# Mixture-of-experts phase: splitting the next block's preparation into stages spread over the current block's expert loop on the tensor, scalar and vector engines

A Trainium2 kernel in raw Bass, reviewed for correctness before it was run.

## The reference

~~~python
import numpy as np
import jax
import jax.numpy as jnp
def _softmax(x, axis=-1):
    return jax.nn.softmax(x, axis=axis)
def _gelu(x):
    return jax.nn.gelu(x, approximate=True)
def _silu(x):
    return jax.nn.silu(x)
def _sigmoid(x):
    return jax.nn.sigmoid(x)
def _layernorm(x, axis=-1, eps=1e-05):
    m = jnp.mean(x, axis=axis, keepdims=True)
    v = jnp.var(x, axis=axis, keepdims=True)
    return (x - m) / jnp.sqrt(v + eps)
def _scatter_add(tgt, idx, src, axis=0):
    return tgt.at[idx].add(src)
def _segment_sum(src, seg, n):
    return jax.ops.segment_sum(src, seg, n)
kernel_name = 'mk_seq_preln_d1_jaxref_r8_fcbb38'
def setup_inputs(seed: int=0):
    np.random.seed(seed)
    _w = jnp.asarray
    def _L0_attn_setup():
        import jax, jax.numpy as jnp
        import numpy as np
        B, N, DIM = (2, 256, 128)
        HEADS, DHEAD = (16, 64)
        GNN_DEPTH = 2
        EPS = 1e-05
        def layer_norm(x, gamma):
            mu = jnp.mean(x, axis=-1, keepdims=True)
            var = jnp.var(x, axis=-1, keepdims=True)
            return (x - mu) / jnp.sqrt(var + EPS) * gamma
        key = jax.random.key(seed)
        ks = jax.random.split(key, 12)
        hd = HEADS * DHEAD
        s = lambda fan: 1.0 / np.sqrt(fan)
        return {'x': jax.random.normal(ks[0], (B, N, DIM), dtype=jnp.float32), 'gamma_in': jnp.ones((DIM,), dtype=jnp.float32), 'Wq': jax.random.normal(ks[1], (DIM, hd), dtype=jnp.float32) * s(DIM), 'Wk': jax.random.normal(ks[2], (DIM, hd), dtype=jnp.float32) * s(DIM), 'Wv': jax.random.normal(ks[3], (DIM, hd), dtype=jnp.float32) * s(DIM), 'gnn_w': jax.random.normal(ks[4], (GNN_DEPTH, DHEAD, DHEAD), dtype=jnp.float32) * s(DHEAD), 'gnn_b': jnp.zeros((GNN_DEPTH, DHEAD), dtype=jnp.float32), 'lin_w': jax.random.normal(ks[5], (DHEAD, DHEAD), dtype=jnp.float32) * s(DHEAD), 'lin_b': jnp.zeros((DHEAD,), dtype=jnp.float32), 'Wo': jax.random.normal(ks[6], (hd, DIM), dtype=jnp.float32) * s(hd), 'gamma_out': jnp.ones((DIM,), dtype=jnp.float32)}
    _L0_attn_in = _L0_attn_setup()
    def _L0_ffn_setup():
        import jax, jax.numpy as jnp
        import numpy as np
        DIM = 128
        HID = 352
        E = 8
        TOP_K = 2
        EPS = 1e-06
        def _rmsnorm(x, w):
            var = jnp.mean(jnp.square(x), axis=-1, keepdims=True)
            return x * jax.lax.rsqrt(var + EPS) * w
        key = jax.random.key(seed)
        ks = jax.random.split(key, 5)
        x = jax.random.normal(ks[0], (4, 256, DIM), dtype=jnp.float32)
        norm_weight = jnp.ones((DIM,), dtype=jnp.float32)
        router_weight = jax.random.normal(ks[1], (E, DIM), dtype=jnp.float32) * 0.02
        gate_up_weight = jax.random.normal(ks[2], (E, 2 * HID, DIM), dtype=jnp.float32) * (0.02 / np.sqrt(E))
        down_weight = jax.random.normal(ks[3], (E, DIM, HID), dtype=jnp.float32) * (0.02 / np.sqrt(E))
        residual_alpha = jnp.float32(1.0)
        return {'x': x, 'norm_weight': norm_weight, 'router_weight': router_weight, 'gate_up_weight': gate_up_weight, 'down_weight': down_weight, 'residual_alpha': residual_alpha}
    _L0_ffn_in = _L0_ffn_setup()
    _d = {'L0_attn_x': _L0_attn_in['x'], 'L0_attn_gamma_in': _L0_attn_in['gamma_in'], 'L0_attn_Wq': _L0_attn_in['Wq'], 'L0_attn_Wk': _L0_attn_in['Wk'], 'L0_attn_Wv': _L0_attn_in['Wv'], 'L0_attn_gnn_w': _L0_attn_in['gnn_w'], 'L0_attn_gnn_b': _L0_attn_in['gnn_b'], 'L0_attn_lin_w': _L0_attn_in['lin_w'], 'L0_attn_lin_b': _L0_attn_in['lin_b'], 'L0_attn_Wo': _L0_attn_in['Wo'], 'L0_attn_gamma_out': _L0_attn_in['gamma_out'], 'L0_ffn_norm_weight': _L0_ffn_in['norm_weight'], 'L0_ffn_router_weight': _L0_ffn_in['router_weight'], 'L0_ffn_gate_up_weight': _L0_ffn_in['gate_up_weight'], 'L0_ffn_down_weight': _L0_ffn_in['down_weight'], 'L0_ffn_residual_alpha': _L0_ffn_in['residual_alpha']}
    _x0 = _d['L0_attn_x']
    _d['L0_attn_x'] = jax.random.normal(jax.random.fold_in(jax.random.key(seed), 1), (16, 256, 128), dtype=_x0.dtype)
    del _x0
    return _d
def reference(L0_attn_x, L0_attn_gamma_in, L0_attn_Wq, L0_attn_Wk, L0_attn_Wv, L0_attn_gnn_w, L0_attn_gnn_b, L0_attn_lin_w, L0_attn_lin_b, L0_attn_Wo, L0_attn_gamma_out, L0_ffn_norm_weight, L0_ffn_router_weight, L0_ffn_gate_up_weight, L0_ffn_down_weight, L0_ffn_residual_alpha):
    def _L0_attn_ref(x, gamma_in, Wq, Wk, Wv, gnn_w, gnn_b, lin_w, lin_b, Wo, gamma_out):
        import jax, jax.numpy as jnp
        import numpy as np
        B, N, DIM = (2, 256, 128)
        HEADS, DHEAD = (16, 64)
        GNN_DEPTH = 2
        EPS = 1e-05
        def layer_norm(x, gamma):
            mu = jnp.mean(x, axis=-1, keepdims=True)
            var = jnp.var(x, axis=-1, keepdims=True)
            return (x - mu) / jnp.sqrt(var + EPS) * gamma
        b, n, _ = x.shape
        scale = DHEAD ** (-0.5)
        xn = layer_norm(x, gamma_in)
        q = (xn @ Wq).reshape(b, n, HEADS, DHEAD).transpose(0, 2, 1, 3) * scale
        k = (xn @ Wk).reshape(b, n, HEADS, DHEAD).transpose(0, 2, 1, 3)
        v = (xn @ Wv).reshape(b, n, HEADS, DHEAD).transpose(0, 2, 1, 3)
        sim = jnp.einsum('bhid,bhjd->bhij', q, k)
        mask_value = -jnp.finfo(sim.dtype).max
        causal_mask = jnp.triu(jnp.ones((n, n), dtype=bool), k=1)
        sim = jnp.where(causal_mask, mask_value, sim)
        attn = jax.nn.softmax(sim.astype(jnp.float32), axis=-1)
        out = jnp.einsum('bhij,bhjd->bhid', attn, v)
        adj = attn.reshape(b * HEADS, n, n)
        adj = jnp.clip(adj + jnp.eye(n, dtype=adj.dtype), 0.0, 1.0)
        deg = jnp.sum(adj, axis=-1, keepdims=True)
        feats = v.reshape(b * HEADS, n, DHEAD)
        for l in range(GNN_DEPTH):
            h = feats @ gnn_w[l] + gnn_b[l]
            h = jnp.einsum('bij,bjd->bid', adj, h) / deg
            feats = jax.nn.gelu(h + feats, approximate=False)
        gnn_out = feats @ lin_w + lin_b
        out = out + gnn_out.reshape(b, HEADS, n, DHEAD)
        out = out.transpose(0, 2, 1, 3).reshape(b, n, HEADS * DHEAD)
        return layer_norm(out @ Wo, gamma_out)
    def _L0_ffn_ref(x, norm_weight, router_weight, gate_up_weight, down_weight, residual_alpha):
        import jax, jax.numpy as jnp
        import numpy as np
        DIM = 128
        HID = 352
        E = 8
        TOP_K = 2
        EPS = 1e-06
        def _rmsnorm(x, w):
            var = jnp.mean(jnp.square(x), axis=-1, keepdims=True)
            return x * jax.lax.rsqrt(var + EPS) * w
        normed = _rmsnorm(x, norm_weight)
        logits = jnp.einsum('bsd,ed->bse', normed, router_weight)
        probs = jax.nn.softmax(logits, axis=-1)
        topk_w, topk_idx = jax.lax.top_k(probs, TOP_K)
        topk_w = topk_w / jnp.sum(topk_w, axis=-1, keepdims=True)
        combine = jnp.sum(jax.nn.one_hot(topk_idx, E, dtype=normed.dtype) * topk_w[..., None], axis=-2)
        moe_out = jnp.zeros_like(x)
        for e in range(E):
            gu = jnp.einsum('bsd,hd->bsh', normed, gate_up_weight[e])
            gate, up = (gu[..., :HID], gu[..., HID:])
            hidden = jax.nn.silu(gate) * up
            out_e = jnp.einsum('bsh,dh->bsd', hidden, down_weight[e])
            moe_out = moe_out + combine[..., e, None] * out_e
        alpha = jnp.clip(residual_alpha, -0.5, 2.0)
        return x + alpha * moe_out
    x = L0_attn_x
    x = x + _L0_attn_ref(_layernorm(x, axis=-1), L0_attn_gamma_in, L0_attn_Wq, L0_attn_Wk, L0_attn_Wv, L0_attn_gnn_w, L0_attn_gnn_b, L0_attn_lin_w, L0_attn_lin_b, L0_attn_Wo, L0_attn_gamma_out)
    x = x + _L0_ffn_ref(_layernorm(x, axis=-1), L0_ffn_norm_weight, L0_ffn_router_weight, L0_ffn_gate_up_weight, L0_ffn_down_weight, L0_ffn_residual_alpha)
    return x
_drawn_inputs = setup_inputs
def setup_inputs(seed=0):
    import zlib
    import numpy as np
    out = dict(_drawn_inputs(seed))
    spreads = {'L0_attn_gamma_in': (1.0, 0.2),
     'L0_attn_gnn_b': (0.0, 0.1),
     'L0_attn_lin_b': (0.0, 0.1),
     'L0_attn_gamma_out': (1.0, 0.2),
     'L0_ffn_norm_weight': (1.0, 0.6)}
    factors = {'L0_ffn_router_weight': 8.0, 'L0_ffn_gate_up_weight': 8.0, 'L0_ffn_down_weight': 8.0}
    for name, (base, spread) in spreads.items():
        noise = np.random.default_rng([zlib.crc32(name.encode()), seed]).standard_normal(out[name].shape)
        drawn = base * np.exp(spread * noise) if base else spread * noise
        out[name] = jnp.asarray(drawn.astype(out[name].dtype))
    for name, factor in factors.items():
        out[name] = (out[name] * factor).astype(out[name].dtype)
    return out
~~~

## The kernel before

This version deadlocked:

~~~text
DeadlockException: Deadlock detected!
simulate(): machine quiescent with 37 timeline(s) still parked — deadlock:
  core 0 I-1983: parked on DeviceAcquire { device: Engine { engine: PE, component: WAIT_STAGE }, role: OTHER, parts: DeviceParts { mask: 65535, mode: 0 } }
  core 0 I-1983: parked on SemWait { wait: SyncWait { sync_type: semaphore, id: 163, ant_name: Some("d_h"), wait_mode: sem_ge_imm, wait_value: Some(16), wait_reg: None }, receive_overhead_ns: 29 }
  core 0 I-1984: parked on DeviceAcquire { device: Engine { engine: PE, component: WAIT_STAGE }, role: OTHER, parts: DeviceParts { mask: 65535, mode: 0 } }
  core 0 I-1985: parked on DeviceAcquire { device: Engine { engine: PE, component: WAIT_STAGE }, role: OTHER, parts: DeviceParts { mask: 65535, mode: 0 } }
  core 0 I-1987: parked on DeviceAcquire { device: Engine { engine: PE, component: WAIT_STAGE }, role: OTHER, parts: DeviceParts { mask: 65535, mode: 0 } }
  core 0 I-1988: parked on DeviceAcquire { device: Engine { engine: PE, component: WAIT_STAGE }, role: OTHER, parts: DeviceParts { mask: 65535, mode: 0 } }
  core 0 I-1989: parked on DeviceAcquire { device: Engine { engine: PE, component: WAIT_STAGE }, role: OTHER, parts: DeviceParts { mask: 65535, mode: 0 } }
  core 0 I-1990: parked on DeviceAcquire { device: Engine { engine: PE, component: WAIT_STAGE }, role: OTHER, parts: DeviceParts { mask: 65535, mode: 0 } }
[cut]
~~~

Parts that the change does not touch are left out, as marked.

~~~python
from contextlib import ExitStack
import concourse.bass as bass
from concourse import mybir
P = 128
BATCHES, TOKENS, DIM = 16, 256, 128
HEADS, DHEAD = 16, 64
PAIRS = HEADS // 2
TILES = TOKENS // P
HD = HEADS * DHEAD
ALL = BATCHES * TOKENS
EXPERTS, HID = 8, 352
BLOCK = 512
BLOCKS, BT = ALL // BLOCK, BLOCK // P
CHUNKS = [(c, min(P, HID - c)) for c in range(0, HID, P)]
NC = len(CHUNKS)
EPS_LN, EPS_RMS = 1e-5, 1e-6
MASKED = -3.0e38
SCALE = DHEAD ** -0.5
f32, f32r, bf16, u32 = mybir.dt.float32, mybir.dt.float32r, mybir.dt.bfloat16, mybir.dt.uint32
ALU = mybir.AluOpType
ACT = mybir.ActivationFunctionType
X = mybir.AxisListType.X
class Signal:
    def __init__(self, sem, per):
        self.sem, self.per = sem, per
    def wait(self, engine, turn, k):
        engine.wait_ge(self.sem, turn * self.per + k)
def build_program(nc, x, wq, wk, wv, wvT, gnn_w, gnn_b, lin_wT, lin_b, wo, gamma_in, gamma_out,
# ... lines 29 to 31 left out
    def sb(name, shape, dt=f32, where=ctx):
        return where.enter_context(nc.sbuf_tensor(name, shape, dt))
    def sem(name):
        return ctx.enter_context(nc.semaphore(name))
    with ctx:
        bank = [ctx.enter_context(nc.psum_tensor(f"bank{i}", [P, 512], f32)) for i in range(8)]
# ... lines 38 to 102 left out
        gu_lo = sb("gu_lo", [P, EXPERTS, 2 * HID], f32r)
        dn = sb("dn", [P, EXPERTS, NC, DIM])
        zt_hi = sb("zt_hi", [P, ALL], f32r)
        zt_lo = sb("zt_lo", [P, ALL], f32r)
# ... lines 107 to 125 left out
        sg = sb("sg", [P, 2, BLOCK])
        hT = sb("hT", [P, 2, NC, BLOCK])
        acc = sb("acc", [P, 2, BT, DIM])
        w_x0, w_x, w_w, w_small = sem("w_x0"), sem("w_x"), sem("w_w"), sem("w_small")
# ... lines 130 to 161 left out
        k_gu = sem("k_gu")
        s_gt = Signal(sem("s_gt"), EXPERTS * NC)
        s_up = Signal(sem("s_up"), EXPERTS * NC)
        a_sg = Signal(sem("a_sg"), EXPERTS * NC)
        d_h = Signal(sem("d_h"), EXPERTS * NC)
        s_dn = Signal(sem("s_dn"), EXPERTS)
        d_acc = Signal(sem("d_acc"), EXPERTS)
        o_out = [Signal(sem(f"o_out{i}"), 16) for i in range(2)]
        def xt(t):
            return slice(t * P, (t + 1) * P)
        def tokens(b):
            return bass.ds(b * TILES, TILES)
        block = ctx.enter_context(nc.Block())
        @block.sync
        def _(sp):
            xv = x.rearrange("(t p) d -> p t d", p=P)
            sp.dma_start(x_all[:, 0:TILES, :], xv[:, 0:TILES, :]).then_inc(w_x0, 16)
            for dst, src in ((gin[:, :], gamma_in), (normw[:, :], norm_w), (rtT[:, :], routerT),
                             (gout[:, :], gamma_out.to_broadcast([P, DIM])),
                             (alph[:, :], alpha.to_broadcast([P, 1]))):
                sp.dma_start(dst, src).then_inc(w_small, 16)
            for n, w in enumerate((wq, wk, wv)):
                sp.dma_start(raw[:, n, :], w).then_inc(w_w, 16)
            sp.dma_start(wvt[:, :, :], wvT.rearrange("(g p) d -> p g d", p=P)).then_inc(w_w, 16)
            sp.dma_start(wo_sb[:, :, :], wo.rearrange("(g p) d -> p g d", p=P)).then_inc(w_w, 16)
            sp.wait_ge(k_pool, 1)
            for h in range(2):
                at_ = slice(h * DHEAD, (h + 1) * DHEAD)
                for l in range(2):
                    sp.dma_start(gw[at_, l, at_], gnn_w[l]).then_inc(w_small, 16)
                    sp.dma_start(gb[at_, l:l + 1], gnn_b[l:l + 1, :].rearrange("o d -> d o")).then_inc(w_small, 16)
                sp.dma_start(linT[at_, at_], lin_wT).then_inc(w_small, 16)
                sp.dma_start(lb[at_, :], lin_b).then_inc(w_small, 16)
            sp.dma_start(x_all[:, TILES:, :], xv[:, TILES:, :]).then_inc(w_x, 16)
            d_y.wait(sp, BATCHES - 1, 1)
            for e in range(EXPERTS):
                if e >= 2:
                    sp.wait_ge(k_gu, 2 * (e - 1))
                sp.dma_start(raw_gu[:, e % 2, :], guT[e]).then_inc(w_gu[e % 2], 16)
                for c, (at_, n) in enumerate(CHUNKS):
                    sp.dma_start(dn[0:n, e, c, :], downT[e, at_:at_ + n, :]).then_inc(w_dn[e], 16)
            ov = out.rearrange("(k t p) d -> k p t d", p=P, t=BT)
            with sp.Fori(0, BLOCKS // 2) as i:
                for half_ in range(2):
                    k = i * 2 + half_
                    d_acc.wait(sp, k, EXPERTS)
                    sp.dma_start(ov[bass.ds(k, 1), :, :, :].rearrange("o p t d -> p (o t) d"),
                                 acc[:, half_, :, :]).then_inc(o_out[half_].sem, 16)
            for done in o_out:
                done.wait(sp, BLOCKS // 2, 0)
        SMALL_ALL = 17 * 16
        POWERS = (3, 9, 13)
        NORMED, GAP, ROUTED = 14, 18, 24
        @block.gpsimd
        def _(pool):
            nc.gpsimd.memset(gw[:, :, :], 0.0)
            nc.gpsimd.memset(linT[:, :], 0.0).then_inc(k_pool, 1)
            nc.gpsimd.memset(half[:, :], -0.5)
            nc.gpsimd.memset(ident[:, :], 0.0)
            nc.gpsimd.memset(idw[:, :], 0.0)
            nc.gpsimd.memset(maskf[:, :], 0.0)
            nc.gpsimd.memset(kT[:, :, :, :], 0.0).then_inc(k_pool, 1)
            pool.wait_ge(k_pool, 2)
            for m in (ident[:, :], idw[:, P:2 * P]):
                nc.gpsimd.affine_select(out=m, in_=m, compare_op=ALU.not_equal, fill=1.0,
                                        base=0, pattern=[[-1, P]], channel_multiplier=1)
            nc.gpsimd.affine_select(out=maskf[:, :], in_=maskf[:, :], compare_op=ALU.is_ge, fill=MASKED,
                                    base=0, pattern=[[-1, P]], channel_multiplier=1).then_inc(k_pool, 1)
            def deviation(b, step, d_step):
                d_ln.wait(pool, b, d_step)
                nc.gpsimd.tensor_tensor(rstd[:, :], ve[:, :], half[:, 0:TILES], ALU.pow).then_inc(p_ln.sem, 1)
            def graph(b, n):
                s = n % 3
                d_w.wait(pool, b, n + 1)
                nc.gpsimd.tensor_tensor(ea[:, s], ea[:, s],
                                        wgt[:, s, 0:2].unsqueeze(2).to_broadcast([P, 2, P]), ALU.mult)
                nc.gpsimd.tensor_tensor(eb[:, s], eb[:, s],
                                        wgt[:, s, 2:4].unsqueeze(2).to_broadcast([P, 2, 2 * P]),
                                        ALU.mult).then_inc(p_g.sem, 1)
                nc.gpsimd.tensor_tensor(deg[:, s], den[:, s, :].unsqueeze(2).to_broadcast([P, 4, DHEAD]),
                                        rs[:, s, :].unsqueeze(2).to_broadcast([P, 4, DHEAD]),
                                        ALU.mult).then_inc(p_deg.sem, 1)
            deviation(0, 0, 3)
            deviation(0, 1, 7)
            for n in range(PAIRS):
                graph(0, n)
            with pool.Fori(0, BATCHES - 1) as b:
                deviation(b + 1, 0, 3)
                deviation(b + 1, 1, 7)
                for n in range(PAIRS):
                    graph(b + 1, n)
            def prepare(k):
                for i, step in enumerate(POWERS):
                    d_st.wait(pool, k, step)
                    nc.gpsimd.tensor_tensor(rs4[:, :], ve4[:, :], half[:, :], ALU.pow).then_inc(p_st.sem, 1)
            d_y.wait(pool, BATCHES - 1, 1)
            nc.gpsimd.iota(iot[:, :], pattern=[[1, EXPERTS]], base=0, channel_multiplier=0,
                           allow_small_or_imprecise_dtypes=True).then_inc(k_pool, 1)
            prepare(0)
            with pool.Fori(0, BLOCKS - 1) as k:
                prepare(k + 1)
        @block.tensor
        def _(pe):
# ... lines 265 to 369 left out
            def phase1(b, before):
                queries_keys(b, 0)
                for n in range(PAIRS + 2):
# ... lines 373 to 378 left out
                    if n >= 2:
                        differences(b, n - 2)
                        degrees(b, n - 2)
                    if n == 1 and before is not None:
                        output_natural(before)
            def layer1(b, n):
# ... lines 385 to 408 left out
            def output_part(b, n):
                if n == 0:
                    d_a.wait(pe, b, PAIRS)
                product(bank[7][:, 0:TOKENS], wo_sb[:, n, :], aT[:, n, :], False, False)
                a_f2.wait(pe, b, n + 1)
                mm = product(bank[7][:, 0:TOKENS], lwo[:, n, :], f2T[:, n % 2, :], False, n == PAIRS - 1)
                if n == PAIRS - 1:
                    mm.then_inc(s_y.sem, 1)
            def phase2(b, before, after):
                if before is not None:
                    d_y.wait(pe, before, 1)
                output_start(b)
                for n in range(PAIRS + 3):
                    if n < PAIRS:
                        layer1(b, n)
                    if 0 <= n - 1 < PAIRS:
                        layer2_in(b, n - 1)
                    if 0 <= n - 2 < PAIRS:
                        layer2(b, n - 2)
                    if 0 <= n - 3 < PAIRS:
                        output_part(b, n - 3)
                    if after is not None:
                        if n == 7:
                            d_a.wait(pe, b, PAIRS)
                            x_transposed(after)
                        if n == 9:
                            a_f1.wait(pe, b, PAIRS)
                            values(after, 0)
                            values(after, 1)
                        if n == 10:
                            values(after, 2)
                            values(after, 3)
            prepare_weights()
            x_transposed(0)
            pe.wait_ge(k_dve, 8)
            for c in range(4):
                values(0, c)
            phase1(0, None)
            with pe.Fori(0, BATCHES - 2) as b:
                phase2(b, None, b + 1)
                phase1(b + 1, b)
            phase2(BATCHES - 2, None, BATCHES - 1)
            phase1(BATCHES - 1, BATCHES - 2)
            phase2(BATCHES - 1, None, None)
            output_natural(BATCHES - 1)
            def prepare(k):
                d_st.wait(pe, k, NORMED)
                for t in range(BT):
                    mm = nc.tensor.transpose(bank[6][:, xt(t)], z4[:, t, :], ident[:, :])
                mm.then_inc(s_zt.sem, 1)
                a_zt.wait(pe, k, 1)
                for t in range(BT):
                    mm = product(bank[7][:, t * EXPERTS:(t + 1) * EXPERTS], zT[:, xt(t)], rtT[:, :], True, True)
                mm.then_inc(s_lg.sem, 1)
            def gate_up(k, e, c):
                i = e * NC + c
                at_, n = CHUNKS[c]
                for part, o, done in ((0, bank[i % 2], s_gt), (1, bank[2 + i % 2], s_up)):
                    cols = slice(part * HID + at_, part * HID + at_ + n)
                    if part == 0 and i >= 2:
                        a_sg.wait(pe, k, i - 1)
                    if part == 1 and i >= 2:
                        d_h.wait(pe, k, i - 1)
                    now = bass.ds(k * BLOCK, BLOCK)
                    product3(o[0:n, :], gu_hi[:, e, cols], gu_lo[:, e, cols],
                             zt_hi[:, now], zt_lo[:, now]).then_inc(done.sem, 1)
            def down(k, e):
                d_h.wait(pe, k, (e + 1) * NC)
                if e >= 2:
                    d_acc.wait(pe, k, e - 1)
                for t in range(BT):
                    for c, (_, n) in enumerate(CHUNKS):
                        mm = product(bank[4 + e % 2][:, xt(t)], hT[0:n, e % 2, c, xt(t)], dn[0:n, e, c, :],
                                     c == 0, c == NC - 1)
                mm.then_inc(s_dn.sem, 1)
            def experts(k, first, after):
                a_zt.wait(pe, k, 1)
                d_zl.wait(pe, k, 1)
                for e in range(EXPERTS):
                    if first:
                        pe.wait_ge(k_gu, 2 * (e + 1))
                        pe.wait_ge(w_dn[e], 16 * NC)
                    for c in range(NC):
                        gate_up(k, e, c)
                        if c == 0 and e >= 1:
                            down(k, e - 1)
                    if e == 5 and after is not None:
                        prepare(after)
                down(k, EXPERTS - 1)
            prepare(0)
            experts(0, True, 1)
            with pe.Fori(1, BLOCKS - 1) as k:
                experts(k, False, k + 1)
            experts(BLOCKS - 1, False, None)
        @block.scalar
        def _(act):
            def copy(o, i, **more):
                return nc.scalar.activation(o, i, ACT.Copy, **more)
            def prepare_weights():
                act.wait_ge(k_pe, 2)
                copy(lwo[:, 0:4, :], bank[2][:, :].rearrange("p (g n) -> p g n", g=4))
                copy(lwo[:, 4:8, :], bank[3][:, :].rearrange("p (g n) -> p g n", g=4))
                act.wait_ge(k_pe, 3)
                copy(yb[:, :], bank[5][:, 0:1]).then_inc(k_act, 1)
            def x_high(b, earlier):
                s_xt.wait(act, b, 1)
                if earlier is not None:
                    s_f1.wait(act, earlier, PAIRS)
                copy(xt_hi[:, :], bank[6][:, 0:TOKENS], scale=gin[:, :]).then_inc(a_xt.sem, 1)
            def values(b, c):
                s_v.wait(act, b, c + 1)
                t, h = c // 2, c % 2
                copy(vnat[:, t, h * 512:(h + 1) * 512], bank[c % 2][:, :]).then_inc(a_v.sem, 1)
            def queries_keys(b, n):
                s_qk.wait(act, b, n + 1)
                copy(qT[:, n % 2, :], bank[0][:, 0:TOKENS])
                for a in range(2):
                    rows = slice(a * DHEAD, (a + 1) * DHEAD)
                    done = copy(kT[rows, n % 2, a, :], bank[0][rows, TOKENS:], scale=SCALE)
                done.then_inc(a_qk.sem, 1)
            def exps(b, n, t):
                d_max.wait(act, b, 2 * n + 1 + t)
                s, width = n % 3, (t + 1) * P
                e = eb if t else ea
                for a in range(2):
                    i = 2 * t + a
                    done = nc.scalar.activation(e[:, s, a, :], bank[1 + t][:, a * width:(a + 1) * width], ACT.Exp,
                                                bias=nmax[:, s, i:i + 1], accum_out=ssum[:, s, i:i + 1])
                done.then_inc(a_exp.sem, 1)
            def graph(b, n):
                s_t.wait(act, b, n + 1)
                copy(gt0[:, n, :, :], bank[3][:, :].rearrange("p (a i) -> p a i", a=2))
                copy(gt1[:, n, :, :], bank[4][:, 0:2 * P].rearrange("p (a i) -> p a i", a=2)).then_inc(a_gt.sem, 1)
# ... lines 542 to 546 left out
                for n in range(PAIRS + 2):
                    if n < PAIRS:
                        exps(b, n, 0)
                    if n >= 2:
                        graph(b, n - 2)
                    if n < PAIRS:
                        exps(b, n, 1)
                    if n + 1 < PAIRS:
                        queries_keys(b, n + 1)
                    if n >= 2:
                        differences(b, n - 2)
            def gelu1(b, n):
                s_f1.wait(act, b, n + 1)
                nc.scalar.activation(f1T[:, n % 4, :], bank[n % 2][:, 0:TOKENS], ACT.Gelu,
                                     bias=gb[:, 0:1]).then_inc(a_f1.sem, 1)
            def gelu2(b, n):
                d_z2.wait(act, b, n + 1)
                nc.scalar.activation(f2T[:, n % 2, :], z2[:, n % 2, :], ACT.Gelu,
                                     bias=gb[:, 1:2]).then_inc(a_f2.sem, 1)
            def phase2(b, after):
                for n in range(PAIRS + 3):
                    if n < PAIRS:
                        gelu1(b, n)
                    if 0 <= n - 2 < PAIRS:
                        gelu2(b, n - 2)
                    if after is not None and n == 8:
                        x_high(after, b)
                if after is not None:
                    for c in range(4):
                        values(after, c)
            act.wait_ge(w_small, SMALL_ALL)
            act.wait_ge(k_pool, 2)
            prepare_weights()
            x_high(0, None)
            for c in range(4):
                values(0, c)
            phase1(0)
            with act.Fori(0, BATCHES - 2) as b:
                phase2(b, b + 1)
                phase1(b + 1)
            phase2(BATCHES - 2, BATCHES - 1)
            phase1(BATCHES - 1)
            phase2(BATCHES - 1, None)
            def prepare(k):
                s_zt.wait(act, k, 1)
                copy(zT[:, :], bank[6][:, :], scale=normw[:, :]).then_inc(a_zt.sem, 1)
                d_st.wait(act, k, GAP)
                nc.scalar.activation(th[:, :], gap[:, :], ACT.Tanh, scale=0.5).then_inc(a_th.sem, 1)
            def experts(k, after):
                for i in range(EXPERTS * NC):
                    n = CHUNKS[i % NC][1]
                    s_gt.wait(act, k, i + 1)
                    if i >= 2:
                        d_h.wait(act, k, i - 1)
                    nc.scalar.activation(sg[0:n, i % 2, :], bank[i % 2][0:n, :], ACT.Silu).then_inc(a_sg.sem, 1)
                    if after is not None and i == 6 * NC:
                        prepare(after)
            prepare(0)
            with act.Fori(0, BLOCKS - 1) as k:
                experts(k, k + 1)
            experts(BLOCKS - 1, None)
        @block.vector
        def _(dve):
            V = nc.vector
            def split(hi, lo, src, sign=1.0):
                return V.tensor_scalar(hi, src, sign, None, ALU.mult), lo
            def prepare_weights():
                dve.wait_ge(k_pool, 3)
                V.tensor_copy(ident_bf[:, :], ident[:, :])
                for a in range(2):
                    V.tensor_copy(mask[:, a, :], maskf[:, :])
                dve.wait_ge(w_small, SMALL_ALL)
                V.tensor_tensor(gwi[:, :], gw[:, 0, :], ident[:, :], ALU.add).then_inc(k_dve, 1)
                dve.wait_ge(w_w, 5 * 16)
                V.tensor_copy(v_hi[:, :], raw[:, 2, :])
                for n in range(2):
                    V.tensor_copy(w_hi[:, n, :], raw[:, n, :])
                V.tensor_scalar(w_hi[:, 2, :], raw[:, 2, :], -1.0, None, ALU.mult).then_inc(k_dve, 1)
                dve.wait_ge(k_dve, 2)
                V.tensor_tensor(v_lo[:, :], raw[:, 2, :], v_hi[:, :].bitcast(f32), ALU.subtract)
                for n in range(2):
                    V.tensor_tensor(w_lo[:, n, :], raw[:, n, :], w_hi[:, n, :].bitcast(f32), ALU.subtract)
                V.scalar_tensor_tensor(w_lo[:, 2, :], raw[:, 2, :], -1.0, w_hi[:, 2, :].bitcast(f32),
                                       ALU.mult, ALU.subtract).then_inc(k_dve, 1)
                dve.wait_ge(k_pe, 1)
                for h in range(2):
                    V.tensor_copy(mv_hi[:, h * 512:(h + 1) * 512], bank[h][:, :]).then_inc(k_dve, 1)
                dve.wait_ge(k_dve, 5)
                for h in range(2):
                    cols = slice(h * 512, (h + 1) * 512)
                    V.tensor_tensor(mv_lo[:, cols], bank[h][:, :], mv_hi[:, cols].bitcast(f32),
                                    ALU.subtract)
                dve.wait_ge(k_pe, 3)
                V.tensor_copy(cy_hi[:, :], bank[4][:, 0:P]).then_inc(k_dve, 1)
                dve.wait_ge(k_dve, 6)
                V.tensor_tensor(cy_lo[:, :], bank[4][:, 0:P], cy_hi[:, :].bitcast(f32),
                                ALU.subtract).then_inc(k_dve, 1)
                dve.wait_ge(k_act, 1)
                dve.wait_ge(k_dve, 7)
                V.tensor_copy(rs[:, 0, 0:1], gin[:, :]).then_inc(k_dve, 1)
            def wait_ahead(signal, turn, k):
# ... lines 648 to 718 left out
            def phase1(b, before):
                if before is not None:
                    output_bias(before)
                for n in range(PAIRS + 3):
# ... lines 723 to 726 left out
                    if 0 <= n - 3 < PAIRS:
                        attended(b, n - 3)
                    if n == 2 and before is not None:
                        output_kept(before)
            def layer2_in(b, n):
                s_g1.wait(dve, b, n + 1)
                V.tensor_copy(g1[:, n % 2, :, :],
                              bank[2 + n % 2][:, 0:TOKENS].rearrange("p (t d) -> p t d", t=TILES)).then_inc(d_g1.sem, 1)
            def layer2_out(b, n):
                s_h2.wait(dve, b, n + 1)
                V.tensor_tensor(z2[:, n % 2, :], bank[4 + n % 2][:, 0:TOKENS], f1T[:, n % 4, :],
                                ALU.add).then_inc(d_z2.sem, 1)
            def phase2(b, after):
                for n in range(PAIRS + 2):
                    if 0 <= n - 1 < PAIRS:
                        layer2_in(b, n - 1)
                    if 0 <= n - 2 < PAIRS:
                        layer2_out(b, n - 2)
                    if after is not None:
                        norm_step(after, n)
                        if n == 9:
                            x_low(after)
            dve.wait_ge(w_x0, 16)
            for i in range(6):
                norm_step(0, i)
            prepare_weights()
            x_low(0)
            phase1(0, None)
            dve.wait_ge(w_x, 16)
            with dve.Fori(0, BATCHES - 2) as b:
                phase2(b, b + 1)
                phase1(b + 1, b)
            phase2(BATCHES - 2, BATCHES - 1)
            phase1(BATCHES - 1, BATCHES - 2)
            phase2(BATCHES - 1, None)
            output_bias(BATCHES - 1)
            output_kept(BATCHES - 1)
            def split_gate_up(e):
                dve.wait_ge(w_gu[e % 2], 16 * (e // 2 + 1))
                V.tensor_copy(gu_hi[:, e, :], raw_gu[:, e % 2, :]).then_inc(k_gu, 1)
                dve.wait_ge(k_gu, 2 * e + 1)
                V.tensor_tensor(gu_lo[:, e, :], raw_gu[:, e % 2, :], gu_hi[:, e, :].bitcast(f32),
                                ALU.subtract).then_inc(k_gu, 1)
            class Steps:
                def __init__(self, k):
                    self.k, self.n = k, 0
                def done(self, ins):
                    self.n += 1
                    ins.then_inc(d_st.sem, 1)
                def ready(self):
                    d_st.wait(dve, self.k, self.n)
                def ready_ahead(self):
                    wait_ahead(d_st, self.k, self.n)
            def prepare(k):
                s = Steps(k)
                now = bass.ds(k * BT, BT)
                y, x1 = y_all[:, now, :], x_all[:, now, :]
                def tile(whole, t):
                    return whole[:, bass.ds(k * BT + t, 1), :].rearrange("p o d -> p (o d)")
                def moments(src):
                    if s.n:
                        s.ready_ahead()
                    for t in range(BT):
                        last = V.bn_stats(st4[:, t, :], src(t))
                    s.done(last)
                    s.ready_ahead()
                    for t in range(BT):
                        last = V.bn_aggr(mv4[:, t, :], st4[:, t, :])
                    s.done(last)
                    s.ready()
                    s.done(V.tensor_scalar(ve4[:, :], mv4[:, :, 1], EPS_LN, None, ALU.add))
                moments(lambda t: tile(y_all, t))
                p_st.wait(dve, k, 1)
                for t in range(BT):
                    last = V.tensor_scalar(t4[:, t, :], tile(y_all, t), mv4[:, t, 0:1], rs4[:, t:t + 1],
                                           ALU.subtract, ALU.mult)
                s.done(last)
                s.ready()
                s.done(V.tensor_tensor(t4[:, :, :], t4[:, :, :],
                                       gout[:, :].unsqueeze(1).to_broadcast([P, BT, DIM]), ALU.mult))
                s.ready()
                s.done(V.tensor_tensor(x1, x1, t4[:, :, :], ALU.add))
                moments(lambda t: tile(x_all, t))
                p_st.wait(dve, k, 2)
                for t in range(BT):
                    last = V.tensor_scalar(t4[:, t, :], tile(x_all, t), mv4[:, t, 0:1], rs4[:, t:t + 1],
                                           ALU.subtract, ALU.mult)
                s.done(last)
                s.ready()
                s.done(V.tensor_tensor(x1, x1, t4[:, :, :], ALU.add))
                for t in range(BT):
                    last = V.scalar_tensor_tensor(sq4[:, t, :], t4[:, t, :], 1.0, t4[:, t, :], ALU.mult,
                                                  ALU.mult, accum_out=ss4[:, t:t + 1])
                s.done(last)
                s.ready()
                s.done(V.tensor_scalar(ve4[:, :], ss4[:, :], 1.0 / DIM, EPS_RMS, ALU.mult, ALU.add))
                p_st.wait(dve, k, 3)
                for t in range(BT):
                    last = V.tensor_scalar(z4[:, t, :], t4[:, t, :], rs4[:, t:t + 1], None, ALU.mult)
                s.done(last)
                a_zt.wait(dve, k, 1)
                s.ready()
                s.done(V.tensor_copy(zt_hi[:, bass.ds(k * BLOCK, BLOCK)], zT[:, :]))
                s.ready()
                V.tensor_tensor(zt_lo[:, bass.ds(k * BLOCK, BLOCK)], zT[:, :],
                                zt_hi[:, bass.ds(k * BLOCK, BLOCK)].bitcast(f32), ALU.subtract).then_inc(d_zl.sem, 1)
                s_lg.wait(dve, k, 1)
                s.done(V.tensor_copy(lg[:, :, :], bank[7][:, 0:BT * EXPERTS].rearrange("p (t e) -> p t e", t=BT)))
                s.ready_ahead()
                for t in range(BT):
                    last = V.max(top[:, t, :], lg[:, t, :])
                s.done(last)
                s.ready()
                s.done(V.tensor_tensor(gap[:, :], top[:, :, 0], top[:, :, 1], ALU.subtract))
                for t in range(BT):
                    last = V.max_index(topi[:, t, :], top[:, t, :], lg[:, t, :])
                s.done(last)
                s.ready()
                s.done(V.tensor_copy(topf[:, :, :], topi[:, :, 0:2]))
                s.ready()
                dve.wait_ge(k_pool, 4)
                for r in range(2):
                    last = V.tensor_tensor(eq[:, r, :, :], iot[:, :].unsqueeze(1).to_broadcast([P, BT, EXPERTS]),
                                           topf[:, :, r:r + 1].to_broadcast([P, BT, EXPERTS]), ALU.is_equal)
                s.done(last)
                a_th.wait(dve, k, 1)
                V.tensor_scalar(wt2[:, 0, :], th[:, :], 1.0, 0.5, ALU.add, ALU.mult)
                s.done(V.tensor_scalar(wt2[:, 1, :], th[:, :], -0.5, 0.5, ALU.mult, ALU.add))
                s.ready()
                s.done(V.tensor_scalar(wt2[:, :, :], wt2[:, :, :], alph[:, :], None, ALU.mult))
                s.ready()
                for r in range(2):
                    last = V.tensor_tensor(eq[:, r, :, :], eq[:, r, :, :],
                                           wt2[:, r, :].unsqueeze(2).to_broadcast([P, BT, EXPERTS]), ALU.mult)
                s.done(last)
                s.ready()
                V.tensor_tensor(comb[:, bass.ds(k, 1), :, :].rearrange("p o t e -> p (o t) e"), eq[:, 0, :, :],
                                eq[:, 1, :, :], ALU.add).then_inc(d_comb.sem, 1)
                assert s.n == d_st.per == ROUTED
            def hidden(k, i):
                e, c = i // NC, i % NC
                n = CHUNKS[c][1]
                a_sg.wait(dve, k, i + 1)
                s_up.wait(dve, k, i + 1)
                if c == 0 and e >= 2:
                    s_dn.wait(dve, k, e - 1)
                V.tensor_tensor(hT[0:n, e % 2, c, :], bank[2 + i % 2][0:n, :], sg[0:n, i % 2, :],
                                ALU.mult).then_inc(d_h.sem, 1)
            def add_expert(k, slot, e):
                s_dn.wait(dve, k, e + 1)
                if e > 0:
                    d_acc.wait(dve, k, e)
                for t in range(BT):
                    into = acc[:, slot, t, :]
                    w = comb[:, bass.ds(k, 1), t, e:e + 1].rearrange("p o e -> p (o e)")
                    src = x_all[:, bass.ds(k * BT + t, 1), :].rearrange("p o d -> p (o d)") if e == 0 else into
                    last = V.scalar_tensor_tensor(into, bank[4 + e % 2][:, xt(t)], w, src, ALU.mult, ALU.add)
                last.then_inc(d_acc.sem, 1)
            def experts(k, slot, after, loading=False, turn=None):
                d_comb.wait(dve, k, 1)
                if turn is not None:
                    o_out[slot].wait(dve, turn, 0)
                for e in range(EXPERTS):
                    if loading and e + 1 < EXPERTS:
                        split_gate_up(e + 1)
                    for c in range(NC):
                        hidden(k, e * NC + c)
                        if c == 1 and e > 0:
                            add_expert(k, slot, e - 1)
                    if e == 4 and after is not None:
                        prepare(after)
                add_expert(k, slot, EXPERTS - 1)
            V.tensor_scalar(alph[:, :], alph[:, :], -0.5, 2.0, ALU.max, ALU.min).then_inc(k_dve, 1)
            dve.wait_ge(k_dve, 9)
            prepare(0)
            split_gate_up(0)
            experts(0, 0, 1, loading=True)
            experts(1, 1, 2)
            with dve.Fori(1, BLOCKS // 2 - 1) as i:
                experts(i * 2, 0, i * 2 + 1, turn=i)
                experts(i * 2 + 1, 1, i * 2 + 2, turn=i)
            experts(BLOCKS - 2, 0, BLOCKS - 1, turn=BLOCKS // 2 - 1)
            experts(BLOCKS - 1, 1, None, turn=BLOCKS // 2 - 1)
def kernel(**inputs):
    import numpy as np
    import concourse.bacc as bacc
    from concourse.bass_utils import run_bass_kernel_spmd
    a = {n[3:]: np.asarray(v) for n, v in inputs.items()}
    given = dict(
        x=a["attn_x"].reshape(ALL, DIM), wq=a["attn_Wq"], wk=a["attn_Wk"], wv=a["attn_Wv"],
        wvT=a["attn_Wv"].T, gnn_w=a["attn_gnn_w"], gnn_b=a["attn_gnn_b"], lin_wT=a["attn_lin_w"].T,
        lin_b=a["attn_lin_b"].reshape(DHEAD, 1), wo=a["attn_Wo"], gamma_in=a["attn_gamma_in"].reshape(DIM, 1),
        gamma_out=a["attn_gamma_out"].reshape(1, DIM), norm_w=a["ffn_norm_weight"].reshape(DIM, 1),
        routerT=a["ffn_router_weight"].T, guT=a["ffn_gate_up_weight"].transpose(0, 2, 1),
        downT=a["ffn_down_weight"].transpose(0, 2, 1), alpha=a["ffn_residual_alpha"].reshape(1, 1))
    given = {n: np.ascontiguousarray(v) for n, v in given.items()}
    nc = bacc.Bacc("TRN2", target_bir_lowering=False, num_devices=1)
    args = {n: nc.dram_tensor(f"in_{n}", v.shape, f32, kind="ExternalInput").ap() for n, v in given.items()}
    out = nc.dram_tensor("out", (ALL, DIM), f32, kind="ExternalOutput").ap()
    build_program(nc, out=out, **args)
    r = run_bass_kernel_spmd(nc, [{f"in_{n}": v for n, v in given.items()}], core_ids=[0])
    return r.results[0]["out"].reshape(BATCHES, TOKENS, DIM)
~~~

## The change

While one block of 512 tokens runs through the eight experts, the next block's norms, transpose, hi/lo split, router logits, top-2 choice and shares are computed in the gaps. The former `prepare` on vector, tensor and scalar becomes smaller stages: `norms`, `z_split`, `best_two` and `shares` on vector, `block_transposed` and `logits` on tensor, `block_transposed` and `shares` on scalar. Each stage is placed after the stage that feeds it, in the same expert or up to two experts later, so that no in-order engine holds up the expert pipeline waiting for a neighbour. The step counter `d_st` carries across stages through `NORMED`, `SPLIT`, `GAP`, `CHOSEN` and `ROUTED`.

~~~diff
--- before.py
+++ after.py
@@ -210,9 +210,9 @@
             for done in o_out:
                 done.wait(sp, BLOCKS // 2, 0)
         SMALL_ALL = 17 * 16
         POWERS = (3, 9, 13)
-        NORMED, GAP, ROUTED = 14, 18, 24
+        NORMED, SPLIT, GAP, CHOSEN, ROUTED = 14, 15, 18, 21, 24
         @block.gpsimd
         def _(pool):
             nc.gpsimd.memset(gw[:, :, :], 0.0)
             nc.gpsimd.memset(linT[:, :], 0.0).then_inc(k_pool, 1)
@@ -450,13 +450,14 @@
             phase2(BATCHES - 2, None, BATCHES - 1)
             phase1(BATCHES - 1, BATCHES - 2)
             phase2(BATCHES - 1, None, None)
             output_natural(BATCHES - 1)
-            def prepare(k):
+            def block_transposed(k):
                 d_st.wait(pe, k, NORMED)
                 for t in range(BT):
                     mm = nc.tensor.transpose(bank[6][:, xt(t)], z4[:, t, :], ident[:, :])
                 mm.then_inc(s_zt.sem, 1)
+            def logits(k):
                 a_zt.wait(pe, k, 1)
                 for t in range(BT):
                     mm = product(bank[7][:, t * EXPERTS:(t + 1) * EXPERTS], zT[:, xt(t)], rtT[:, :], True, True)
                 mm.then_inc(s_lg.sem, 1)
@@ -491,12 +492,15 @@
                     for c in range(NC):
                         gate_up(k, e, c)
                         if c == 0 and e >= 1:
                             down(k, e - 1)
-                    if e == 5 and after is not None:
-                        prepare(after)
+                    if e == 3 and after is not None:
+                        block_transposed(after)
+                    if e == 4 and after is not None:
+                        logits(after)
                 down(k, EXPERTS - 1)
-            prepare(0)
+            block_transposed(0)
+            logits(0)
             experts(0, True, 1)
             with pe.Fori(1, BLOCKS - 1) as k:
                 experts(k, False, k + 1)
             experts(BLOCKS - 1, False, None)
@@ -586,11 +590,12 @@
                 phase1(b + 1)
             phase2(BATCHES - 2, BATCHES - 1)
             phase1(BATCHES - 1)
             phase2(BATCHES - 1, None)
-            def prepare(k):
+            def block_transposed(k):
                 s_zt.wait(act, k, 1)
                 copy(zT[:, :], bank[6][:, :], scale=normw[:, :]).then_inc(a_zt.sem, 1)
+            def shares(k):
                 d_st.wait(act, k, GAP)
                 nc.scalar.activation(th[:, :], gap[:, :], ACT.Tanh, scale=0.5).then_inc(a_th.sem, 1)
             def experts(k, after):
                 for i in range(EXPERTS * NC):
@@ -598,11 +603,14 @@
                     s_gt.wait(act, k, i + 1)
                     if i >= 2:
                         d_h.wait(act, k, i - 1)
                     nc.scalar.activation(sg[0:n, i % 2, :], bank[i % 2][0:n, :], ACT.Silu).then_inc(a_sg.sem, 1)
-                    if after is not None and i == 6 * NC:
-                        prepare(after)
-            prepare(0)
+                    if after is not None and i == 4 * NC:
+                        block_transposed(after)
+                    if after is not None and i == 7 * NC:
+                        shares(after)
+            block_transposed(0)
+            shares(0)
             with act.Fori(0, BLOCKS - 1) as k:
                 experts(k, k + 1)
             experts(BLOCKS - 1, None)
         @block.vector
@@ -767,19 +775,19 @@
                 dve.wait_ge(k_gu, 2 * e + 1)
                 V.tensor_tensor(gu_lo[:, e, :], raw_gu[:, e % 2, :], gu_hi[:, e, :].bitcast(f32),
                                 ALU.subtract).then_inc(k_gu, 1)
             class Steps:
-                def __init__(self, k):
-                    self.k, self.n = k, 0
+                def __init__(self, k, n):
+                    self.k, self.n = k, n
                 def done(self, ins):
                     self.n += 1
                     ins.then_inc(d_st.sem, 1)
                 def ready(self):
                     d_st.wait(dve, self.k, self.n)
                 def ready_ahead(self):
                     wait_ahead(d_st, self.k, self.n)
-            def prepare(k):
-                s = Steps(k)
+            def norms(k):
+                s = Steps(k, 0)
                 now = bass.ds(k * BT, BT)
                 y, x1 = y_all[:, now, :], x_all[:, now, :]
                 def tile(whole, t):
                     return whole[:, bass.ds(k * BT + t, 1), :].rearrange("p o d -> p (o d)")
@@ -823,14 +831,20 @@
                 p_st.wait(dve, k, 3)
                 for t in range(BT):
                     last = V.tensor_scalar(z4[:, t, :], t4[:, t, :], rs4[:, t:t + 1], None, ALU.mult)
                 s.done(last)
+                assert s.n == NORMED
+            def z_split(k):
+                s = Steps(k, NORMED)
                 a_zt.wait(dve, k, 1)
                 s.ready()
                 s.done(V.tensor_copy(zt_hi[:, bass.ds(k * BLOCK, BLOCK)], zT[:, :]))
                 s.ready()
                 V.tensor_tensor(zt_lo[:, bass.ds(k * BLOCK, BLOCK)], zT[:, :],
                                 zt_hi[:, bass.ds(k * BLOCK, BLOCK)].bitcast(f32), ALU.subtract).then_inc(d_zl.sem, 1)
+                assert s.n == SPLIT
+            def best_two(k):
+                s = Steps(k, SPLIT)
                 s_lg.wait(dve, k, 1)
                 s.done(V.tensor_copy(lg[:, :, :], bank[7][:, 0:BT * EXPERTS].rearrange("p (t e) -> p t e", t=BT)))
                 s.ready_ahead()
                 for t in range(BT):
@@ -848,8 +862,11 @@
                 for r in range(2):
                     last = V.tensor_tensor(eq[:, r, :, :], iot[:, :].unsqueeze(1).to_broadcast([P, BT, EXPERTS]),
                                            topf[:, :, r:r + 1].to_broadcast([P, BT, EXPERTS]), ALU.is_equal)
                 s.done(last)
+                assert s.n == CHOSEN
+            def shares(k):
+                s = Steps(k, CHOSEN)
                 a_th.wait(dve, k, 1)
                 V.tensor_scalar(wt2[:, 0, :], th[:, :], 1.0, 0.5, ALU.add, ALU.mult)
                 s.done(V.tensor_scalar(wt2[:, 1, :], th[:, :], -0.5, 0.5, ALU.mult, ALU.add))
                 s.ready()
@@ -892,15 +909,25 @@
                     for c in range(NC):
                         hidden(k, e * NC + c)
                         if c == 1 and e > 0:
                             add_expert(k, slot, e - 1)
-                    if e == 4 and after is not None:
-                        prepare(after)
+                    if after is not None:
+                        if e == 1:
+                            norms(after)
+                        if e == 5:
+                            z_split(after)
+                        if e == 6:
+                            best_two(after)
+                        if e == 7:
+                            shares(after)
                 add_expert(k, slot, EXPERTS - 1)
             V.tensor_scalar(alph[:, :], alph[:, :], -0.5, 2.0, ALU.max, ALU.min).then_inc(k_dve, 1)
             dve.wait_ge(k_dve, 9)
-            prepare(0)
+            norms(0)
+            z_split(0)
             split_gate_up(0)
+            best_two(0)
+            shares(0)
             experts(0, 0, 1, loading=True)
             experts(1, 1, 2)
             with dve.Fori(1, BLOCKS // 2 - 1) as i:
                 experts(i * 2, 0, i * 2 + 1, turn=i)
~~~

## The check

The check is the build for the chip, then a run in the instruction-level simulator with its race detector on. The run must end, and the outputs must be finite and agree with the reference within bounds. The ways it can end:

A. it passes
B. a data race: two accesses to the same memory (SBUF, PSUM or DRAM) that nothing orders, a PSUM bank conflict among them
C. a semaphore race: a wait that different increments can meet, or an increment or clear that is not ordered with a wait and can change what the wait sees
D. deadlock or hang: instructions wait on each other for ever, whether the build finds the cycle, the simulator stops, or the run times out
E. NaN or inf turns up in an output or on the way
F. wrong values: finite, but they differ from the reference by more than the check allows
G. a read of memory that was never written or still holds another tile's data, or an access out of bounds
H. the build refuses the kernel: no space, an operand or instruction that the hardware rules do not allow, or a check of the builder such as low-precision accumulation
I. the chip stops the program with an error

## The review, before the run

**The old cycle.** PE stopped at `d_h` >= 16, which is gate_up 17 (e=5, c=2) of block 0. Vector was inside `prepare(1)` after e=4, waiting for `a_zt`. That needed PE's transpose, which came only after e=5.

**Wait order in the new schedule** (block k, next block k+1):
- Vector runs `norms` after hidden 5. It waits only on `p_st`, and gpsimd depends only on `d_st` steps 3, 9 and 13. Closed.
- PE runs `block_transposed` after gate_up 11 and needs `d_st` 14. Gate_up 11 already waited for `d_h` >= 10, which comes after `norms`.
- Scalar copies `zT` after silu 12. Silu 12 needs gate_up 12, which PE issues after the transposes, so `s_zt` is on its way.
- PE runs `logits` after gate_up 14 and needs `a_zt`. Silu 12 needs only `d_h` >= 11, and vector reaches that with no wait on logits.
- Vector runs `z_split` after hidden 17 and `best_two` after hidden 20. Their feeders sit at silu 12 and gate_up 14.
- Scalar runs `shares` after silu 21 and needs step 18 from `best_two`, behind hidden 20. Hidden 20 needs silu 20 and gate_up 20, both earlier.
- Vector runs `shares` after hidden 23. Hidden 22 needs silu 22, which follows scalar's tanh. No cycle.

**Block 0 loading.** `split_gate_up(e+1)` opens vector's iteration e. SP's load for expert e+1 needs `k_gu` >= 2e, so only splits up to e-1. Moving `split_gate_up(0)` ahead of `best_two(0)` is safe. By then `a_zt` and `p_st` have ordered all attention work on PE, scalar and gpsimd.

**Counts.**
- `norms`: 3 + 1 + 1 + 1 + 3 + 1 + 1 + 1 + 1 + 1 = 14. `z_split` makes 15.
- `best_two`: copy 16, max 17, gap 18, index 19, float copy 20, equality 21. `shares`: 22, 23, 24. The asserts and `GAP = 18` agree.
- `s_zt`, `a_zt`, `s_lg`, `a_th`, `d_zl` and `d_comb` get one increment per block. Prologue, loops and epilogue cover blocks 0 to 7 on every engine.

**Reuse of single buffers.**
- `z4`: rewritten by `norms(k+1)` after vector's `a_zt` wait in `z_split(k)`, which follows PE's reads.
- bank 6: scalar's read raises `a_zt`; vector waits on it, then raises `d_st` 14 for k+1, on which PE waits.
- `zT`: PE's `logits(k)` precedes `s_zt` of k+1 in PE order. Vector's split reads precede the `d_h` that scalar waits for at silu 12.
- bank 7: the `lg` copy of k precedes `d_st` 14 of k+1.
- `gap` and `th`: vector's `a_th.wait(dve, k, 1)` and scalar's `d_st.wait(act, k, GAP)` order both directions.
- `zt_hi`, `zt_lo`, `comb` and `x_all` use separate slices per block.

**Expert pipeline across blocks.**
- Gate_up 0 and 1 have no wait of their own, but `down(k, 7)` waited for `d_h` 24. That frees banks 0 to 3 and `sg`.
- `down(k+1, 0)` waits for `d_h` 3, which follows `add_expert(k, 7)`, so banks 4 and 5 are free.
- `hT` is free because `add_expert(k, 7)` waited for `s_dn` 8.
- `acc` is guarded by `o_out[slot].wait(dve, turn, 0)`, at 16, 32 and 48 for blocks 2, 4 and 6.

**Same-engine reads after writes.** Each stage restarts `Steps` at the right count and keeps its `ready()` calls. `shares` opens with the `a_th` wait, and `eq` is read only after step 23.

**Shapes, space, numerics.** No allocation or formula changes. Shares are 0.5(1 + tanh(gap/2)) and its complement, the softmax over two logits. The last chunk's 96 rows are sliced everywhere.

**Least trust.** The steady-state expert loops with register-held turns and offsets, from block 1 on, come after the point where the earlier run stopped, so that run is no evidence for them. Near-tied second and third experts could also flip under attention rounding.

Chances: A 83%, B 4%, C 1%, D 4%, E 1%, F 4%, G 1%, H 2%, I 0%.
Forecast: A.

## The result

The version passed the check.

## Why

The only earlier run shown hung, and the new version removes the cycle behind that hang.

**The hang before.** In the old vector code, `prepare(after)` followed expert 4's `hidden` calls, so it started with `d_h` at 15. Inside it, `a_zt.wait(dve, k, 1)` came before any further `hidden`. The transposes behind that `a_zt` stood in PE's `prepare`, after all of expert 5's `gate_up` calls.

The last of those is gate_up 17, whose up half waits `d_h.wait(pe, k, i - 1)`, that is 16. Vector waited for a transpose behind gate_up 17, and gate_up 17 waited for vector's sixteenth `hidden`. The tool message names that wait: `d_h` with value 16. The old code held a second cycle, which no move on vector alone would have mended: PE's `prepare` also waited for `a_zt` before gate_up 18, while scalar copied `zT` only after silu 18, which needs gate_up 18.

**Transpose.** `norms` now runs after `hidden` 5, waits on no other engine than gpsimd, and stops at step 14. PE transposes after gate_up 11, which needs `d_h` 10, and nothing on vector before that needs PE's transpose. Scalar copies after silu 12, whose gate_up 12 PE issues after the transposes. Had PE's stage stood after expert 5, scalar would have parked with `a_sg` at 13 while gate_up 15 needs 14: a hang (not run).

**Logits.** PE's `logits` follows gate_up 14, which needs `a_sg` 13 and `d_h` 13. Vector does not ask for `s_lg` until `best_two`, after `hidden` 20. With `best_two` after expert 3, `d_h` would have stood at 12 (not run).

**Shares.** Scalar waits for `GAP` after silu 21, and `best_two` sits behind `hidden` 20, which needs nothing from scalar past silu 20. At the old point, `i == 6 * NC`, scalar would have parked after silu 18 while `hidden` 19 needed silu 19 (not run). On vector, `hidden` 22 needs silu 22, which follows the tanh, so `a_th` is already on its way.

**Step counts.** Each stage restarts `Steps` at 0, `NORMED`, `SPLIT` or `CHOSEN`. The running counts at their ends are 14, 15, 21 and 24. A start value too low would have weakened every `ready()` in that stage; `assert s.n == CHOSEN` and its siblings refuse that while the program is built.

**Single buffers.**
- `z4` and bank 6 are released by `a_zt.wait(dve, k, 1)` in `z_split(k)`. Vector raises step 14 of the next block only after it, and PE waits for that step.
- Bank 7 is read by the `lg` copy, which also precedes that step.
- `zT` is rewritten after silu 12. By then PE's `logits(k)` stands before the transposes in PE order, and vector's split reads precede the `d_h` that silu 12 waited for.
- `gap` and `th` are held by `a_th` one way and `d_st` the other.

**Trips.** The new stages run for blocks 0 to 7 on all three engines: a prologue for block 0 and seven `after` calls.

**What the evidence does not settle.** The two runs differ by the whole change, so they do not show which moves were needed; by the code, moving the stages of one engine alone would not have been enough. The body of `wait_ahead`, used by `ready_ahead()`, is left out above; that its waits suffice rests on the pass alone. No timing is shown, so whether the spread hides the preparation work is open.

## On a chip

The Trainium skill's page "ScalarE: Activation LUTs" says activation functions are piecewise cubics with a per-function error budget, so small differences on a chip could change a near tie for the second expert; nothing shown says how closely the simulator follows those tables. The pass covers the orderings the race detector saw, and no chip run is shown.

## The review in hindsight

The forecast of A was right. The deciding step was to rebuild the old cycle as numbers, `d_h` at 15 against a wait for 16 at gate_up 17, and then place every new wait between numbered `gate_up`, silu and `hidden` calls. "Gate_up 11 already waited for `d_h` >= 10, which comes after `norms`" closes the transpose stage. "Hidden 22 needs silu 22, which follows scalar's tanh" closes the last one.

The review also checked that the single buffers survive the longer stretch between their stages, a danger that splitting `prepare` could have brought in. Its least trusted place, the loops with register-held turns, was a fair choice, since the earlier run stopped in block 0; the pass has now covered them. No real flaw appears in its counts. It did not say that its claim about the kept `ready()` calls partly rests on `wait_ahead`, whose body is left out above.

## What to carry to other kernels

When work for the next block is threaded through in-order engines, number the calls of the main pipeline on each engine and write down the semaphore value reached at each insertion point. For every stage that waits, check that its feeder can be reached without a value that the waiting engine has yet to raise, directly or through a third engine; here 15 against 16 was the hang seen. After splitting a stage, recheck the single buffers between its parts and restart any step counter at the right value, with an assert at each boundary.
